# A change to a kernel

A Trainium2 kernel in raw Bass. Each change is traced through the code before it is run; then its result is given, and at the end why.

## The inputs

From the reference program:

~~~python
kernel_name = 'mk_sandwich_d1_jaxref_r8_e312d3'
~~~

The reference program's inputs, by name, type and shape:

~~~text
L0_attn_x: float32 [16, 256, 128]
L0_attn_W_qkv: float32 [128, 384]
L0_attn_b_qkv: float32 [384]
L0_attn_W_out: float32 [128, 128]
L0_attn_b_out: float32 [128]
L0_ffn_Wfc_s: float32 [128, 512]
L0_ffn_bfc_s: float32 [512]
L0_ffn_Wproj_s: float32 [512, 128]
L0_ffn_bproj_s: float32 [128]
L0_ffn_Wr: float32 [128, 8]
L0_ffn_Wfc: float32 [8, 128, 512]
L0_ffn_bfc: float32 [8, 512]
L0_ffn_Wproj: float32 [8, 512, 128]
L0_ffn_bproj: float32 [8, 128]
~~~

## The kernel

This version passes the check below. Parts that the changes do not touch are left out, as marked.

~~~python
import struct
from contextlib import ExitStack
import concourse.bass as bass
from concourse import mybir
ALU = mybir.AluOpType
ACT = mybir.ActivationFunctionType
F32 = mybir.dt.float32
BF16 = mybir.dt.bfloat16
F32R = mybir.dt.float32r
I32 = mybir.dt.int32
U32 = mybir.dt.uint32
AX_X = mybir.AxisListType.X
P = 128
D = 128
H, E = 16, 8
L = 256
TILES = 4
STEP = TILES * P
HID = 512
CH = HID // P
NE = 8
BLK = 256
# ... lines 23 to 32 left out
def sandwich_kernel(nc, x, w_qkv, b_qkv, w_out, b_out, wfc_s, bfc_s, wproj_s, bproj_s, wr, wfc, bfc, wproj,
# ... lines 34 to 36 left out
    TOKENS = x_rows.shape[0]
    NS = TOKENS // STEP
    NT = TOKENS // P
    PAIRS = 2 * TOKENS
    NB = PAIRS // BLK + NE - 1
    SPARE = NB - PAIRS // BLK
    COUNTED = NS - 2
    EARLY = -(-(2 * STEP * COUNTED - NE * (BLK - 1)) // BLK)
    LIST = TOKENS + BLK
    ROW = D + 1
    WROW = HID + CH * D + CH + D
    B1_AT = HID + CH * D
    B2_AT = B1_AT + CH
    PADS = NE + SPARE
    NBUF = 6
    CLOSED = 2 * NBUF
    CLOSES_AT = 3 * NBUF - 1
    assert NE <= CLOSED + 1 <= CLOSES_AT <= EARLY
    lists = nc.dram_tensor("expert_lists", [NE * LIST + SPARE * BLK, ROW], F32).ap()
    results = nc.dram_tensor("expert_results", [PAIRS + PADS * BLK, D], F32).ap()
    packed = nc.dram_tensor("packed_weights", [NE, P, WROW], F32).ap()
    with ExitStack() as ctx:
# ... lines 59 to 62 left out
        def sem(name):
            return ctx.enter_context(nc.semaphore(name))
# ... lines 65 to 67 left out
        before = sb("before", [P, P], BF16)
        ones_bf = sb("ones_bf", [P, P], BF16)
        keep = sb("keep", [P, 2 * STEP], BF16)
        iota8 = sb("iota8", [P, NE])
        list_base = sb("list_base", [P, NE])
        dest = sb("dest", [P, NS, 2, TILES], I32)
# ... lines 74 to 99 left out
        w1s_sb = sb("w1s_sb", [P, HID])
        w2s_sb = sb("w2s_sb", [P, CH, D])
        NBIAS = NE * CH + CH
# ... lines 103 to 112 left out
        b12 = sb("b12", [P, NE, CH + D])
        pads = sb("pads", [P, PADS, 2, ROW])
# ... lines 115 to 123 left out
        xn_t = early(STEP)
        e_qk = early(2, STEP)
        r_qk = early(2, STEP)
        qk0 = early(2, STEP)
        k1 = early(STEP)
        vdup = early(TILES, 2 * D)
        KV = sb("KV", [P, E, STEP])
        KC = early(STEP)
        pden = early(STEP)
        rden = sb("rden", [P, TILES, H])
        rden8 = early(TILES, E, H)
        qn = early(STEP)
        Z = sb("Z", [P, E, STEP])
        attn = early(TILES, D)
        rows_of_step = [sb(f"rows{n}", [P, 2, TILES, ROW]) for n in range(2)]
        xn2 = sb("xn2", [P, TILES, D])
        xt2 = sb("xt2", [P, STEP])
        hs = sb("hs", [P, CH, STEP])
# ... lines 142 to 155 left out
        pos_of_step = [sb(f"pos{n}", [P, 2 * TILES], I32) for n in range(2)]
# ... lines 157 to 169 left out
        bnum = sb("bnum", [1, NB, NE])
        past = sb("past", [1, NB, NE])
        pastj = sb("pastj", [1, NB, NE])
        b256 = sb("b256", [1, NB])
        tabf = sb("tabf", [1, 2 * NB + NE])
        table = sb("table", [1, 2 * NB], I32)
        ends = sb("ends", [1, NE], I32)
        kvz = [w[:].rearrange("p a t -> p (a t)") for w in (KV, Z)]
        wb = [kvz[n // 3][:, (n % 3) * WROW:(n % 3 + 1) * WROW] for n in range(NBUF)]
        xb = [sb(f"xb{n}", [P, 2, ROW]) for n in range(NBUF)]
        x_hi = [sb(f"x_hi{n}", [P, BLK], F32R) for n in range(2)]
        x_lo = [sb(f"x_lo{n}", [P, BLK], F32R) for n in range(2)]
        hb = [hs[:].rearrange("p c (n t) -> p n c t", n=2)[:, n] for n in range(2)]
        yb = [sb(f"yb{n}", [P, 2, D]) for n in range(NBUF)]
# ... lines 184 to 189 stand in the diff
        bV = [bank(f"bV{n}", [P, STEP]) for n in range(2)]
        bO = bank("bO", [P, STEP])
        bS = bank("bS", [P, STEP])
        bH = bank("bH", [P, STEP])
        ps_den, ps_lg, ps_rank = bB[:, 0:TILES * H], bS[:, 64:64 + TILES * NE], bS[:, 128:128 + TILES * NE]
# ... lines 195 to 200 stand in the diff
            consts setup_pe setup_dve
            ln0_mv ln0_rstd xn_ready t0_done xnt_ready q_mm k_mm v_mm q_read qk_read vdup_ready qk_ready k1_ready
            vt_done kv_prod kc_ready kv_sum p_ready den_done den_inv rden_ready exp_done qn_ready z_ready z1_ready out_done
            ln1_st ln1_mv ve0_ready ve1_ready ve2_ready pow0_done pow1_done pow2_done ln1_rstd attn_ready x1_ready ln2_st ln2_mv ln2_rstd ln0_st
            xn2_ready rows_ready t2_done xt2_ready
            fc_done w1s_hi w1s_lo xt2_rest xt2_lo gelu_done sh_done sh_read
            lg_done lg_read top_ready idx_ready hot_ready hot_both chosen_ready rank_done acc_red acc_ready
            place_ready placed_ready pos_ready scattered scattered_late
            pads_ready spare_in cnt_done cnt_read tab table_ready ends_ready tails_in
            blk_tp blk_xhi blk_whi blk_wlo blk_tr blk_fc blk_gelu blk_mm2 blk_yr
            half_mm2 half_yr diag_ready
            gate_exp gate_w fin_zero fin_sh fin_sum fin_st fin_mv fin_ve fin_pow fin_shift fin_n fin_done out_stored""".split()
        s = {n: sem(n) for n in names}
        wb_in = [sem(f"wb_in{n}") for n in range(NBUF)]
# ... lines 215 to 220 stand in the diff
        def over_blocks(eng, step, extra=0, first=1):
            def one(b, n, t):
                step(b, n, lambda k: t - (k > n))
            for b in range(first * NBUF):
                one(b, b % NBUF, b // NBUF)
            with eng.Fori(first, NB // NBUF) as t:
                for n in range(NBUF):
                    one(t * NBUF + n, n, t)
            for b in range(NB - NB % NBUF, NB + extra):
                one(b, b % NBUF, b // NBUF)
        def Xt(st, j):
            if isinstance(st, int):
                return X[:, TILES * st + j, :]
            return X[:, bass.ds(TILES * st + j, 1), :].rearrange("p o d -> p (o d)")
# ... lines 235 to 242 left out
        def second_set(i):
            return int(isinstance(i, int) and i == NS)
        def from_on(b, first):
            return not isinstance(b, int) or b >= first
        def store(sp, g):
            sp.wait_ge(s["fin_done"], g + 1)
            sp.dma_start(out_rows[g * STEP:(g + 1) * STEP, :].rearrange("(t p) d -> p t d", p=P),
                         SH[:, TILES * g:TILES * (g + 1)]).then_inc(s["out_stored"], 16)
        @block.sync
        def _(sp):
# ... lines 253 to 255 left out
            n = NE * CH
            sp.dma_start(bias_rows[0:n, :], bfc.rearrange("e (c p) -> (e c) p", p=P)).then_inc(s["bias_in"], 16)
            sp.dma_start(bias_rows[n:n + CH, :], bfc_s.rearrange("(c p) -> c p", p=P)).then_inc(s["bias_in"], 16)
# ... lines 259 to 264 left out
            sp.dma_start(w1s_sb[:], wfc_s).then_inc(s["w_rest"], 16)
            sp.dma_start(w2s_sb[:], wproj_s.rearrange("(c p) n -> p c n", p=P)).then_inc(s["w_rest"], 16)
            sp.dma_start(X[:, 2 * TILES:NT, :], xt(2 * TILES, NT)).then_inc(s["x_rest"], 16)
            sp.dma_start(b12[:, :, CH:CH + D], bproj.rearrange("(o e) d -> o e d", o=1).broadcast_to([P, NE, D])
                         ).then_inc(s["b2_in"], 16)
            for e in range(NE):
                sp.dma_start(packed[e, :, 0:HID], wfc[e]).then_inc(s["packed_w"], 16)
                sp.dma_start(packed[e, :, HID:B1_AT].rearrange("p (c n) -> p c n", c=CH),
# ... lines 273 to 275 left out
            sp.dma_start(packed[:, :, B1_AT:WROW].rearrange("e p n -> p e n"), b12[:]).then_inc(s["packed_b"], 16)
# ... lines 277 to 283 left out
            def close_list(e):
                if e == 0:
                    sp.wait_ge(s["ends_ready"], 1)
                at = sp.value_load(ends[0:1, e:e + 1], min_val=e * LIST, max_val=e * LIST + TOKENS)
                sp.dma_start(lists[bass.ds(at, BLK), :].rearrange("(c p) n -> p c n", p=P),
# ... lines 289 to 294 left out
            def load_block(b, n, turn):
                if isinstance(b, int) and b == CLOSES_AT:
                    lists_closed()
                who = sp.value_load(table[0:1, bass.ds(b, 1)], min_val=0, max_val=NE - 1)
                at = sp.value_load(table[0:1, bass.ds(b + NB, 1)], min_val=0,
                                   max_val=NE * LIST + (SPARE - 1) * BLK)
                if from_on(b, NBUF):
                    sp.wait_ge(s["blk_yr"], b - NBUF + 1)
                    alone(sp)
                if isinstance(b, int) and b == NBUF // 2:
                    sp.wait_ge(s["out_done"], NS)
                sp.dma_start(wb[n], packed[bass.ds(who, 1), :, :].rearrange("e p n -> p (e n)")
                             ).then_inc(wb_in[n], 16)
                if isinstance(b, int) and b == 0:
                    sp.wait_ge(s["scattered"], 16 * 2 * TILES * COUNTED)
                sp.dma_start(xb[n][:], lists[bass.ds(at, BLK), :].rearrange("(c p) n -> p c n", p=P)
                             ).then_inc(xb_in[n], 16)
                if isinstance(b, int) and CLOSED - NE < b <= CLOSED:
                    close_list(b - 1 - CLOSED + NE)
# ... lines 314 to 320 stand in the diff
            for g in range(NS - 1):
                store(sp, g)
            for half in range(2):
                j = TILES * (NS - 1) + 2 * half
                sp.wait_ge(s["fin_done"], NS + half)
                sp.dma_start(out_rows[j * P:(j + 2) * P, :].rearrange("(t p) d -> p t d", p=P),
                             SH[:, j:j + 2]).then_inc(s["out_stored"], 16)
            sp.wait_ge(s["out_stored"], 16 * (NS + 1))
        @block.gpsimd
        def _(pool):
            g = nc.gpsimd
            g.memset(bias_raw[:], 0.0).then_inc(s["consts"], 1)
            g.memset(bias3[:], 0.0)
            g.memset(ones3[:], 0.0)
# ... lines 335 to 353 left out
            def inv_std(which, count):
                pool.wait_ge(s[f"ln{which}_mv"], count)
                g.tensor_tensor(ve[:, which], mv[:, which, :, 1], ln_eps[:], ALU.add)
# ... lines 357 to 369 left out
            g.iota(dest[:], [[2 * STEP, NS], [1, 2], [2 * P, TILES]], base=0, channel_multiplier=2)
            g.iota(steps16[:], [[0, NE], [BLK, LIST // BLK - 1]], base=0, channel_multiplier=0,
                   allow_small_or_imprecise_dtypes=True)
            g.iota(bnum[:], [[1, NB], [0, NE]], base=0, channel_multiplier=0, allow_small_or_imprecise_dtypes=True)
            g.iota(b256[:], [[BLK, NB]], base=0, channel_multiplier=0,
                   allow_small_or_imprecise_dtypes=True).then_inc(s["consts"], 1)
            def fill_pads():
# ... lines 377 to 380 left out
                g.iota(pads[:].bitcast(I32)[:, :, :, D:ROW], [[BLK, PADS], [P, 2], [0, 1]], base=PAIRS,
                       channel_multiplier=1).then_inc(s["pads_ready"], 1)
            def scatters(i, first, last):
                if first == 0:
# ... lines 385 to 388 left out
                landed = s["scattered_late"] if isinstance(i, int) and i - 2 >= COUNTED else s["scattered"]
                for m in range(first, last):
# ... lines 391 to 393 left out
            def iteration(i, head, tail, nxt, routed):
# ... lines 395 to 398 left out
                if isinstance(i, int) and i == 0:
                    fill_pads()
                if tail:
                    pool.wait_ge(s["attn_ready"], i)
                    Xs = X[:, bass.ds(TILES * (i - 1), TILES), :]
                    g.tensor_tensor(Xs, Xs, attn[:], ALU.add).then_inc(s["x1_ready"], 1)
                    if not head:
                        scatters(i, 0, 1)
                    inv_std(2, i)
                if head and (nxt or not tail):
                    pool.wait_ge(s["kv_sum"], 4 * i + 1)
                    pool.wait_ge(s["qn_ready"], i + 1)
                    if from_on(i, 1):
                        pool.wait_ge(s["out_done"], i)
                    g.tensor_tensor(Z[:, 1], KV[:, 1], qn[:], ALU.mult).then_inc(s["z1_ready"], 1)
                if routed:
                    scatters(i, 0 if head else 1, 2 * TILES)
# ... lines 416 to 430 stand in the diff
                        in_=yb[n][:, c, :], in_offset=None).then_inc(blk_scat[n], 16)
            over_blocks(pool, scatter_block)
            for n in range(NS):
                m = n % 3
                pool.wait_ge(s["fin_mv"], n + 1)
                g.tensor_tensor(ve[:, m], mv[:, m, :, 1], ln_eps[:], ALU.add)
                g.tensor_tensor(neg_mean[:, m], mv[:, m, :, 0], minus_one[:], ALU.mult).then_inc(s["fin_ve"], 1)
                if n >= 3:
                    pool.wait_ge(s["fin_n"], n - 2)
                pool.wait_ge(s["fin_ve"], n + 1)
                g.tensor_tensor(rstd[:, m], ve[:, m], neg_half[:], ALU.pow).then_inc(s["fin_pow"], 1)
                pool.wait_ge(s["fin_pow"], n + 1)
                g.tensor_tensor(shift[:, m], neg_mean[:, m], rstd[:, m], ALU.mult).then_inc(s["fin_shift"], 1)
        @block.scalar
        def _(act):
# ... lines 446 to 468 left out
            def qk_maps(st, again):
# ... lines 470 to 475 left out
                act.wait_ge(s["k_mm"], st + 1)
                a.activation(e_qk[:, 1], bB[:], ACT.Exp, bias=bk_col[:])
                a.activation(r_qk[:, 1], bB[:], ACT.Relu, bias=bk_col[:]).then_inc(s["qk_read"], 1)
            def v_twice(st, again):
                act.wait_ge(s["v_mm"], st + 1)
                if again:
                    act.wait_ge(s["vt_done"], E * st)
                v = bA[:].rearrange("p (t d) -> p t d", t=TILES)
                a.activation(vdup[:, :, 0:D], v, ACT.Copy)
                a.activation(vdup[:, :, D:2 * D], v, ACT.Copy).then_inc(s["vdup_ready"], 1)
            ln0_apply(0, False)
            rows_to_project(0, False)
            act.wait_ge(s["setup_dve"], 3)
            qk_maps(0, False)
# ... lines 490 to 499 stand in the diff
                a.activation(SH[:, bass.ds(TILES * st, TILES), :], bA[:].rearrange("p (t d) -> p t d", t=TILES),
                             ACT.Copy).then_inc(s["sh_read"], 1)
            def rows_of(i):
                act.wait_ge(s["xn2_ready"], i - 1)
                if from_on(i, 3) and not second_set(i):
                    act.wait_ge(s["scattered"], 16 * 2 * TILES * (min(i - 2, COUNTED) if isinstance(i, int) else i - 2))
                rows = rows_of_step[second_set(i)]
                for k in range(2):
                    a.activation(rows[:, k, :, 0:D], xn2[:], ACT.Copy)
                dst = dest[:, i - 2] if isinstance(i, int) else \
                    dest[:, bass.ds(i - 2, 1)].rearrange("p o k t -> p (o k) t")
                a.activation(rows[:].bitcast(I32)[:, :, :, D:ROW].rearrange("p k t o -> p k (t o)"), dst, ACT.Copy
                             ).then_inc(s["rows_ready"], 1)
            def rest_of_x(i):
                if from_on(i, 3):
                    act.wait_ge(s["fc_done"], CH * (i - 2))
                act.wait_ge(s["xt2_rest"], i - 1)
                a.activation(xt2_lo[:], bT[:], ACT.Copy).then_inc(s["xt2_lo"], 1)
            def attention_out(i):
                if from_on(i, 2):
                    act.wait_ge(s["x1_ready"], i - 1)
                normal(1, lambda j: attn[:, j], lambda j: bO[:, j * D:(j + 1) * D], "attn_ready", i)
            def second_norm(i):
                if from_on(i, 2):
                    act.wait_ge(s["t2_done"], i - 1)
                    act.wait_ge(s["rows_ready"], i - 1)
                normal(2, lambda j: xn2[:, j], lambda j: Xt(i - 1, j), "xn2_ready", i)
            def second_input(i):
                act.wait_ge(s["t2_done"], i)
                a.activation(xt2[:], bT[:], ACT.Copy).then_inc(s["xt2_ready"], 1)
            def iteration(i, head, tail, nxt, routed):
# ... lines 531 to 539 stand in the diff
                    act.wait_ge(s["kc_ready"], i)
                a.activation(k1[:], qk0[:, 1], ACT.Copy, bias=FEAT_EPS).then_inc(s["k1_ready"], 1)
                if routed:
                    rest_of_x(i)
                    gelus(i - 2, 0, 3)
                if tail:
                    attention_out(i)
                act.wait_ge(s["den_inv"], i + 1)
                if from_on(i, 1):
                    act.wait_ge(s["exp_done"], i)
                a.activation(rden8[:], rden[:].unsqueeze(2).broadcast_to([P, TILES, E, H]), ACT.Copy
                             ).then_inc(s["rden_ready"], 1)
                if nxt:
                    ln0_apply(i + 1, True)
                if routed:
                    gelus(i - 2, 3, 4)
# ... lines 556 to 563 left out
                if tail:
                    second_norm(i)
                    act.wait_ge(s["t2_done"], i)
                    if from_on(i, 2):
                        act.wait_ge(s["fc_done"], CH * (i - 1))
# ... lines 569 to 571 left out
            def step(b, n, turn):
                at = b if isinstance(b, int) else -1
                if not isinstance(b, int) or b < NB:
                    act.wait_ge(wb_in[n], 16 * turn(0) + 16)
                    if from_on(b, 2):
                        act.wait_ge(s["blk_fc"], b - 1)
                    a.activation(w_hi[n % 2][:], wb[n][:, 0:HID], ACT.Copy).then_inc(s["blk_whi"], 1)
                if at == 0:
                    shared_out(NS - 2)
                if at == 1:
                    second_norm(NS)
                if from_on(b, 1):
                    m = (n - 1) % NBUF
                    act.wait_ge(s["blk_fc"], b)
                    if from_on(b, 3):
                        act.wait_ge(s["blk_mm2"], b - 2)
                    for c in range(CH):
                        ins = a.activation(hb[m % 2][:, c],
                                           blk_h[m % 2][c // 2][:, (c % 2) * BLK:(c % 2 + 1) * BLK],
                                           ACT.Gelu_apprx_tanh, bias=wb[m][:, B1_AT + c:B1_AT + c + 1])
                    ins.then_inc(s["blk_gelu"], 1)
                if at == 1:
                    second_input(NS)
                if at == 2:
                    rows_of(NS + 1)
                if at == 4:
                    act.wait_ge(s["idx_ready"], NS)
                    a.activation(gates[:, 1], gap[:], ACT.Exp).then_inc(s["gate_exp"], 1)
# ... lines 600 to 612 stand in the diff
                act.wait_ge(s["fin_shift"], n + 1)
                for j in range(TILES):
                    ins = a.activation(SH[:, TILES * n + j], fin_bank[n][:, j * D:(j + 1) * D], ACT.Identity,
                                       bias=shift[:, m, j:j + 1], scale=rstd[:, m, j:j + 1])
                    if j == TILES - 1 or (n == NS - 1 and j == 1):
                        ins.then_inc(s["fin_n"], 1)
        @block.tensor
        def _(pe):
            t = nc.tensor
            pe.wait_ge(s["consts"], 3)
            pe.wait_ge(s["bias_in"], 48)
            pe.wait_ge(s["setup_dve"], 1)
            t.transpose(bS[:, 0:NBIAS], bias_rows[:], ident[0:NBIAS, 0:NBIAS])
            t.transpose(bS[:, 64:67], bqkv_rows[:].rearrange("r e h -> r (e h)"), ident[0:3, 0:3]
# ... lines 627 to 629 left out
            def transposes(src, done):
                for j in range(TILES):
                    ins = t.matmul(bT[:, j * P:(j + 1) * P], src[:, j], ident[:], start=(j == 0), stop=True,
                                   is_transpose=True, skip_group_check=True)
                ins.then_inc(s[done], 1)
            def add_bias(bank, which):
                t.matmul(bank[:].rearrange("p (t d) -> p t d", t=TILES), ones3[:],
                         bias3[:, which].unsqueeze(1).broadcast_to([P, TILES, D]), start=True, stop=False,
                         skip_group_check=True)
            def ln0_transposes(st):
                pe.wait_ge(s["xn_ready"], st + 1)
                if from_on(st, 3):
                    pe.wait_ge(s["xt2_lo"], st - 2)
                transposes(xn, "t0_done")
            def project(st, again):
                pe.wait_ge(s["xnt_ready"], st + 1)
                if from_on(st, 3):
# ... lines 647 to 650 left out
                t.matmul(bB[:], w3[:, D:2 * D], xn_t[:], start=True, stop=True).then_inc(s["k_mm"], 1)
# ... lines 652 to 655 left out
                for j in range(TILES):
                    ins = t.matmul(bA[:, j * D:(j + 1) * D], xn_t[:, j * P:(j + 1) * P], w3[:, 2 * D:3 * D],
                                   start=False, stop=True, skip_group_check=True)
# ... lines 659 to 661 left out
            for d in range(E):
                dst = bV[d // 4][:, (d % 4) * D:(d % 4 + 1) * D]
# ... lines 664 to 669 left out
            def v_rotated(st, d, again):
                if again or d >= 2:
                    pe.wait_ge(s["kv_prod"], E * st + d - 1)
                for j in range(TILES):
                    ins = t.transpose(bV[d % 2][:, j * P:(j + 1) * P], vdup[:, j, d * H:d * H + D], ident[:])
# ... lines 675 to 679 left out
            def fc(st, c, again, bank=bH):
                if again or c >= 1:
                    pe.wait_ge(s["gelu_done"], CH * st + (c if bank is bH else 0))
# ... lines 683 to 686 left out
            def proj(st, c):
                pe.wait_ge(s["gelu_done"], CH * st + c + 1)
                for j in range(TILES):
                    ins = t.matmul(bA[:, j * D:(j + 1) * D], hs[:, c, j * P:(j + 1) * P], w2s_sb[:, c],
                                   start=False, stop=True, skip_group_check=True)
                if c == CH - 1:
                    ins.then_inc(s["sh_done"], 1)
            def proj_bias(st):
                if from_on(st, 1):
                    pe.wait_ge(s["sh_read"], st)
                add_bias(bA, 2)
            def out_part(st, part):
                pe.wait_ge(s["z_ready"], 4 * st + part + 1)
                if part == 1 and not (isinstance(st, int) and st == NS - 1):
                    pe.wait_ge(s["z1_ready"], st + 1)
                for d in ((0,), (1, 2, 3), (4, 5), (6, 7))[part]:
                    for j in range(TILES):
                        ins = t.matmul(bO[:, j * D:(j + 1) * D], Z[:, d, j * P:(j + 1) * P], wout_rot[:, d],
                                       start=False, stop=True, skip_group_check=True)
                if part == 3:
                    ins.then_inc(s["out_done"], 1)
            def logits(i):
                if from_on(i, 3):
                    pe.wait_ge(s["acc_ready"], i - 2)
                if isinstance(i, int) and i == NS:
                    pe.wait_ge(s["cnt_read"], 1)
                for j in range(TILES):
                    ins = t.matmul(ps_lg[:, j * NE:(j + 1) * NE], xt2[:, j * P:(j + 1) * P], wr_sb[:],
                                   start=True, stop=True)
                ins.then_inc(s["lg_done"], 1)
            def ranks(i):
                pe.wait_ge(s["chosen_ready"], i - 1)
                rk = ps_rank.rearrange("p (t e) -> p t e", t=TILES)
                t.matmul(ps_rank, before[:], chosen[:].rearrange("p t e -> p (t e)"), start=True,
                         stop=False, skip_group_check=True)
                for j in range(TILES - 1):
                    n = TILES - 1 - j
                    t.matmul(rk[:, j + 1:, :], ones_bf[:],
                             chosen[:, j, :].unsqueeze(1).broadcast_to([P, n, NE]), start=False, stop=False,
                             skip_group_check=True)
                t.matmul(rk, ones_bf[:], chosen_acc[:].unsqueeze(1).broadcast_to([P, TILES, NE]), start=False,
                         stop=True, skip_group_check=True).then_inc(s["rank_done"], 1)
            def rest_of_x(i):
                pe.wait_ge(s["xt2_ready"], i)
                t.matmul(bT[:], neg_ident[:], xt2_hi[:], start=False, stop=True, skip_group_check=True
                         ).then_inc(s["xt2_rest"], 1)
            def iteration(i, head, tail, nxt, routed):
                again = from_on(i, 1)
                ga = from_on(i, 3)
                if isinstance(i, int) and i == 2:
# ... lines 737 to 740 left out
                if not head:
# ... lines 742 to 747 left out
                    for c in range(CH):
                        fc(i - 2, c, True, spread_h[c])
                    ranks(i)
                    for c in range(CH):
# ... lines 752 to 761 left out
                if head:
                    pe.wait_ge(s["qk_read"], i + 1)
                    pe.wait_ge(s["p_ready"], i + 1)
                    t.matmul(ps_den, ones3[:], eps3[:].broadcast_to([P, TILES * H]), start=True, stop=False,
                             skip_group_check=True)
                    for j in range(TILES):
                        ins = t.matmul(ps_den[:, j * H:(j + 1) * H], pden[:, j * P:(j + 1) * P], head_ones[:],
                                       start=False, stop=True, skip_group_check=True)
# ... lines 770 to 781 left out
                if head:
                    pe.wait_ge(s["rden_ready"], i + 1)
                    for j in range(TILES):
                        ins = t.transpose(bB[:, j * P:(j + 1) * P],
# ... lines 786 to 821 left out
            def total():
                t.matmul(bS[:, 0:NE], ones_bf[:], chosen_acc[:], start=True, stop=False, skip_group_check=True)
                for j in range(TILES):
                    ins = t.matmul(bS[:, 0:NE], ones_bf[:], chosen[:, j, :], start=False, stop=True,
                                   skip_group_check=True)
                ins.then_inc(s["cnt_done"], 1)
            def rows_turned(b, n, turn):
                pe.wait_ge(xb_in[n], 16 * turn(0) + 16)
                if from_on(b, 2):
                    pe.wait_ge(s["blk_tr"], b - 1)
                if isinstance(b, int) and b == 2:
                    pe.wait_ge(s["xt2_ready"], NS)
                for c in range(2):
                    ins = t.transpose(blk_t[n % 2][:, c * P:(c + 1) * P], xb[n][:, c, 0:D], ident[:])
                ins.then_inc(s["blk_tp"], 1)
            def first_layer(b, n, turn):
                m = (n - 1) % NBUF
                pe.wait_ge(wb_in[m], 16 * turn(1) + 16)
                pe.wait_ge(s["blk_tr"], b)
                if from_on(b, 3):
                    pe.wait_ge(s["blk_gelu"], b - 2)
                if isinstance(b, int) and b == 2:
                    pe.wait_ge(s["sh_read"], NS - 1)
                pe.wait_ge(s["blk_wlo"], b)
                for c in range(CH):
                    w = [part[m % 2][:, c * P:(c + 1) * P] for part in (w_hi, w_lo)]
                    h = blk_h[m % 2][c // 2][:, (c % 2) * BLK:(c % 2 + 1) * BLK]
                    t.matmul(h, w[0], x_lo[m % 2][:], start=True, stop=False)
                    t.matmul(h, w[0], x_hi[m % 2][:], start=False, stop=False)
                    ins = t.matmul(h, w[1], x_hi[m % 2][:], start=False, stop=True)
                ins.then_inc(s["blk_fc"], 1)
            def second_layer(b, n):
                m = (n - 2) % NBUF
                pe.wait_ge(s["blk_gelu"], b - 1)
                if from_on(b, 4):
                    pe.wait_ge(s["blk_yr"], b - 3)
                if isinstance(b, int) and b == 2:
# ... lines 859 to 874 stand in the diff
                at = b if isinstance(b, int) else -1
                if at == 2:
                    first_layer(b, n, turn)
                    rows_turned(b, n, turn)
                    logits(NS + 1)
                    second_layer(b, n)
                    return
                if not isinstance(b, int) or b < NB:
                    rows_turned(b, n, turn)
                if from_on(b, 1) and (not isinstance(b, int) or b - 1 < NB):
                    first_layer(b, n, turn)
                if at == 1:
                    pe.wait_ge(s["blk_tr"], 1)
                    pe.wait_ge(s["xn2_ready"], NS)
                    transposes(xn2, "t2_done")
                if at == 3:
                    ranks(NS + 1)
                    total()
                if from_on(b, 2):
                    second_layer(b, n)
            over_blocks(pe, step, extra=2)
            def cleared(g):
                t.matmul(fin_bank[g][:].rearrange("p (t d) -> p t d", t=TILES), zeros[:],
                         zeros[:].unsqueeze(1).broadcast_to([P, TILES, D]), start=True, stop=False,
# ... lines 899 to 907 stand in the diff
                                       skip_group_check=True)
                ins.then_inc(s["fin_sum"], 1)
# ... lines 910 to 923 stand in the diff
                routed_in(g)
        @block.vector
        def _(dve):
            v = nc.vector
            def sums_of(which, src):
                for j in range(TILES):
                    ins = v.bn_stats(bst[:, which, j], src(j))
                ins.then_inc(s[f"ln{which}_st"], 1)
            def mean_var(which, count):
                dve.wait_ge(s[f"ln{which}_st"], count)
                alone(dve)
                for j in range(TILES):
                    ins = v.bn_aggr(mv[:, which, j], bst[:, which, j])
                ins.then_inc(s[f"ln{which}_mv"], 1)
# ... lines 938 to 946 left out
            v.tensor_reduce(head_ones[:], ident[:].rearrange("p (e h) -> p h e", e=E), AX_X, ALU.add)
# ... lines 948 to 956 left out
            v.tensor_copy(b12[:, :, 0:CH], bias_cols[:, 0:NE * CH].rearrange("p (e c) -> p e c", e=NE))
# ... lines 958 to 976 left out
            for half in range(2):
                ins = v.tensor_copy(wout_rot[:, 4 * half:4 * half + 4],
                                    bV[half][:].rearrange("p (a d) -> p a d", a=4))
            ins.then_inc(s["setup_dve"], 1)
            dve.wait_ge(s["x_second"], 16)
            def prod(i, d):
                if d == 1 and from_on(i, 1):
                    dve.wait_ge(s["z1_ready"], i)
                dve.wait_ge(s["vt_done"], E * i + d + 1)
                v.scalar_tensor_tensor(out=KV[:, d], in0=qk0[:, 1], scalar=FEAT_EPS, in1=bV[d % 2][:],
                                       op0=ALU.add, op1=ALU.mult).then_inc(s["kv_prod"], 1)
            def sums(i, part):
                dve.wait_ge(s["kv_prod"], E * i + 2 * part + 2)
                w = KV[:, 2 * part:2 * part + 2].rearrange("p a t -> p (a t)")
                v.tensor_tensor_scan(w, keep[:], w, 0.0, ALU.mult, ALU.add).then_inc(s["kv_sum"], 1)
            def zed(i, part):
# ... lines 993 to 996 left out
                first = 1 if part == 1 and isinstance(i, int) and i == NS - 1 else 2 * part
                n = 2 * part + 2 - first
                v.tensor_tensor(Z[:, first:first + n], KV[:, first:first + n],
                                qn[:].unsqueeze(1).broadcast_to([P, n, STEP]), ALU.mult).then_inc(s["z_ready"], 1)
# ... lines 1001 to 1024 left out
            def route_chosen(i):
                dve.wait_ge(s["hot_ready"], i - 1)
                if from_on(i, 3):
                    dve.wait_ge(s["rank_done"], i - 2)
                v.tensor_tensor(chosen[:], onehot[:, 0], onehot[:, 1], ALU.add).then_inc(s["chosen_ready"], 1)
            def route_sum(i):
                dve.wait_ge(s["chosen_ready"], i - 1)
                v.tensor_reduce(chosen_sum[:], chosen[:].rearrange("p t e -> p e t"), AX_X,
                                ALU.add).then_inc(s["acc_red"], 1)
            def route_place(i):
                dve.wait_ge(s["rank_done"], i - 1)
                v.tensor_tensor(place[:], ps_rank.rearrange("p (t e) -> p t e", t=TILES),
                                list_base[:].unsqueeze(1).broadcast_to([P, TILES, NE]),
                                ALU.add).then_inc(s["place_ready"], 1)
                if not isinstance(i, int) or i <= NS:
                    dve.wait_ge(s["acc_red"], i - 1)
                    v.tensor_tensor(chosen_acc[:], chosen_acc[:], chosen_sum[:], ALU.add
# ... lines 1042 to 1045 left out
            def route_pos(i):
                dve.wait_ge(s["placed_ready"], i - 1)
                if from_on(i, 3) and not second_set(i):
                    dve.wait_ge(s["scattered"], 16 * 2 * TILES * (min(i - 2, COUNTED) if isinstance(i, int) else i - 2))
                pos = pos_of_step[second_set(i)]
                with nc.allow_low_precision(reason="one term of each sum is a row number, the others are zero"):
                    v.tensor_reduce(pos[:], placed[:].rearrange("p k t e -> p (k t) e"), AX_X,
                                    ALU.add).then_inc(s["pos_ready"], 1)
# ... lines 1054 to 1065 left out
            def list_blocks(counts, compare):
                link(v.tensor_tensor(full16[:], counts.unsqueeze(2).broadcast_to([1, NE, M]), steps16[:], compare))
                link(v.tensor_reduce(nblk[:], full16[:], AX_X, ALU.add))
            def block_experts(first, last, ends_of):
                k = last - first
                link(v.tensor_tensor(past[:, 0:k], bnum[:, 0:k], ends_of.unsqueeze(1).broadcast_to([1, k, NE]),
                                     ALU.is_ge))
                link(v.tensor_reduce(tabf[:, first:last], past[:, 0:k], AX_X, ALU.add))
                link(v.tensor_scalar(tabf[:, first:last], tabf[:, first:last], float(NE - 1), None, ALU.min))
            def block_rows(first, last):
                k, at = last - first, tabf[:, NB + first:NB + last]
                link(v.tensor_tensor(pastj[:, 0:k], past[:, 0:k], jump[:].unsqueeze(1).broadcast_to([1, k, NE]),
                                     ALU.mult))
                link(v.tensor_reduce(at, pastj[:, 0:k], AX_X, ALU.add))
                link(v.scalar_tensor_tensor(out=at, in0=at, scalar=first_row[:], in1=b256[:, 0:k], op0=ALU.add,
                                            op1=ALU.add))
                v.tensor_copy(table[:, first:last], tabf[:, first:last])
                v.tensor_copy(table[:, NB + first:NB + last], at).then_inc(s["table_ready"], 1)
            def early_table():
                dve.wait_ge(s["cnt_read"], 1)
                link(v.tensor_scalar(cnt[:], cnt[:], -float(BLK), None, ALU.add))
                list_blocks(cnt[:], ALU.is_ge)
                link(v.tensor_tensor_scan(cum[:], one8[:], nblk[:], 0.0, ALU.mult, ALU.add))
# ... lines 1089 to 1091 left out
                link(v.tensor_scalar(jump[:], done[:, 0:NE], -float(BLK), float(LIST), ALU.mult, ALU.add))
                block_experts(0, EARLY, cum_done[:, 1:])
                block_rows(0, EARLY)
            def late_table(part):
# ... lines 1096 to 1098 left out
                if part == 2:
                    v.tensor_tensor(step_up[:], done[:, 1:], done[:, 0:NE], ALU.subtract)
                    v.tensor_scalar(first_row[:], done[:, 0:1], float(BLK), None, ALU.mult)
                    link(v.tensor_tensor_scan(cum[:], one8[:], nblk[:], 0.0, ALU.mult, ALU.add))
                    link(v.tensor_tensor(step_up[:], step_up[:], nblk[:], ALU.subtract))
                    link(v.tensor_scalar(jump[:], step_up[:], float(BLK), float(LIST), ALU.mult, ALU.add))
                if part == 3:
                    block_experts(EARLY, NB, cum[:])
                if part == 4:
                    block_rows(EARLY, NB)
            def iteration(i, head, tail, nxt, routed):
                again = from_on(i, 1)
                if isinstance(i, int) and i == 1:
                    dve.wait_ge(s["w1s_hi"], 1)
                    v.tensor_tensor(w1s_lo[:], w1s_sb[:], w1s_hi[:].bitcast(F32), ALU.subtract
# ... lines 1114 to 1123 left out
                if head:
# ... lines 1125 to 1127 left out
                    v.scalar_tensor_tensor(out=qk0[:], in0=e_qk[:], scalar=1.0, in1=r_qk[:], op0=ALU.min,
                                           op1=ALU.add).then_inc(s["qk_ready"], 1)
                if nxt:
                    if isinstance(i, int) and i == 1:
# ... lines 1132 to 1139 left out
                if head:
                    dve.wait_ge(s["k1_ready"], i + 1)
                    v.tensor_tensor_scan(KC[:], keep[:, 0:STEP], k1[:], 0.0, ALU.mult,
                                         ALU.add).then_inc(s["kc_ready"], 1)
# ... lines 1144 to 1146 left out
                    v.scalar_tensor_tensor(out=pden[:], in0=qk0[:, 0], scalar=FEAT_EPS, in1=KC[:], op0=ALU.add,
# ... lines 1148 to 1186 left out
                if head:
                    dve.wait_ge(s["exp_done"], i + 1)
                    v.scalar_tensor_tensor(out=qn[:], in0=qk0[:, 0], scalar=FEAT_EPS, in1=bB[:], op0=ALU.add,
# ... lines 1190 to 1209 left out
            def list_ends():
                dve.wait_ge(s["cnt_read"], 2)
                link(v.tensor_tensor(tabf[:, 2 * NB:2 * NB + NE], cnt[:], list_base[0:1, :], ALU.add))
                v.tensor_copy(ends[:], tabf[:, 2 * NB:2 * NB + NE]).then_inc(s["ends_ready"], 1)
            DIAG_LAG = 8
            LATE = 5
            def final_gates():
                dve.wait_ge(s["gate_exp"], 1)
                v.tensor_scalar(gates[:, 0], gates[:, 1], 1.0, None, ALU.add).then_inc(s["gate_w"], 1)
# ... lines 1219 to 1223 left out
            def both_gates(n):
                if isinstance(n, int):
# ... lines 1226 to 1231 left out
            def step(b, n, turn):
                if not isinstance(b, int) or b < NB:
                    dve.wait_ge(s["blk_tp"], b + 1)
                    if from_on(b, 2):
                        dve.wait_ge(s["blk_fc"], b - 1)
                    v.tensor_copy(x_hi[n % 2][:], blk_t[n % 2]).then_inc(s["blk_xhi"], 1)
                    dve.wait_ge(s["blk_whi"], b + 1)
                    v.tensor_tensor(w_lo[n % 2][:], wb[n][:, 0:HID], w_hi[n % 2][:].bitcast(F32), ALU.subtract
                                    ).then_inc(s["blk_wlo"], 1)
                    dve.wait_ge(s["blk_xhi"], b + 1)
                    v.tensor_tensor(x_lo[n % 2][:], blk_t[n % 2], x_hi[n % 2][:].bitcast(F32), ALU.subtract
                                    ).then_inc(s["blk_tr"], 1)
                if isinstance(b, int) and b == 2:
                    for part in (logits_in, route_top, route_hot, route_chosen):
                        part(NS + 1)
                if isinstance(b, int) and b == 3:
                    count(2)
                    route_place(NS + 1)
                    route_pos(NS + 1)
# ... lines 1251 to 1273 stand in the diff
                    late_table(b - LATE + 1)
                if isinstance(b, int) and b == LATE + 1:
                    final_gates()
                if not isinstance(b, int) or DIAG_LAG <= b < NT + DIAG_LAG:
                    both_gates(b - DIAG_LAG)
            over_blocks(dve, step, extra=2, first=2)
            def final_stats(g):
                dve.wait_ge(s["fin_sum"], g + 1)
                for j in range(TILES):
                    ins = v.bn_stats(bst[:, g % 3, j], fin_bank[g][:, j * D:(j + 1) * D])
                ins.then_inc(s["fin_st"], 1)
            def final_mean(g):
                dve.wait_ge(s["fin_st"], g + 1)
                if g >= 3:
# ... lines 1288 to 1291 left out
            def residual(g, first, last):
                a, b = TILES * g + first, TILES * g + last
                v.tensor_tensor(SH[:, a:b], SH[:, a:b], X[:, a:b], ALU.add).then_inc(s["fin_done"], 1)
# ... lines 1295 to 1308 left out
def kernel(**inputs):
# ... lines 1310 to 1323 left out
    return r.results[0]["out_0"]
~~~

## The check

Each version is built for the chip and then run in the instruction-level simulator with its race detector on. The run must end, and the outputs must be finite and agree with the reference within bounds. A version can fail by a data race, a semaphore race, a deadlock, NaN or inf, wrong values, a read of memory that it has not written, or a refusal by the build. The simulator fills memory that was never written with NaN and refuses most reads of bytes that still belong to an earlier tile.

## Change 1, to the kernel above

~~~diff
--- before.py
+++ after.py
@@ -184,6 +184,7 @@
         yrow = [sb(f"yrow{n}", [P, 2, 1], I32) for n in range(NBUF)]
         Y = [w.rearrange("p (n t k d) -> p n t k d", t=TILES, k=2, d=D) for w in kvz]
         PER_Y = Y[0].shape[1]
+        SPLIT = 1
         bT = bank("bT", [P, STEP])
         bA = bank("bA", [P, STEP])
         bB = bank("bB", [P, STEP])
@@ -195,6 +196,11 @@
         blk_t = [bT[:, 0:BLK], bH[:, 0:BLK]]
         blk_h = [[bV[0], bV[1]], [bA, bB]]
         blk_y = [bO, bS]
+        half_bank = [blk_y[(NB - 2) % 2], blk_y[(NB - 1) % 2]]
+        def y_bank(b, m):
+            return blk_y[m % 2]
+        late_h = [bH, bV[1], bV[0], bB]
+        CLEAR_ORDER = [0, 6, 3, 2, 1, 4, 5]
         spread_h = [bH, bV[0], bV[1], bB]
         fin_bank = [bT, bB, bV[0], bV[1], bO, bS, bH, bA]
         names = """waited x_first x_second x_rest w_first w_rest bias_in rows_in b2_in bias_parts packed_w packed_b
@@ -215,6 +221,7 @@
         xb_in = [sem(f"xb_in{n}") for n in range(NBUF)]
         blk_scat = [sem(f"blk_scat{n}") for n in range(NBUF)]
         y_in = [sem(f"y_in{n}") for n in range(NS)]
+        y_part = [sem(f"y_part{n}") for n in range(TILES)]
         block = ctx.enter_context(nc.Block())
         def alone(eng):
             eng.sem_inc(s["waited"], 1)
@@ -314,7 +321,13 @@
             over_blocks(sp, load_block, first=3)
             for n in range(NBUF):
                 sp.wait_ge(blk_scat[n], 32 * ((NB - n + NBUF - 1) // NBUF))
-            for g in range(NS):
+            for g in range(SPLIT):
+                for j in range(TILES):
+                    at = 2 * (g * STEP + j * P)
+                    sp.dma_start(Y[g // PER_Y][:, g % PER_Y, j].rearrange("p k d -> p (k d)"),
+                                 results[at:at + 2 * P, :].rearrange("(p k) d -> p (k d)", k=2)
+                                 ).then_inc(y_part[TILES * g + j], 16)
+            for g in range(SPLIT, NS):
                 sp.dma_start(Y[g // PER_Y][:, g % PER_Y].rearrange("p t k d -> p t (k d)"),
                              results[2 * g * STEP:2 * (g + 1) * STEP, :]
                              .rearrange("(t p k) d -> p t (k d)", p=P, k=2)).then_inc(y_in[g], 16)
@@ -416,15 +429,15 @@
             all_iterations(pool, iteration)
             scatters(NS + 1, 0, 2 * TILES)
             def scatter_block(b, n, turn):
-                last = isinstance(b, int) and b == NB - 1
+                last = isinstance(b, int) and b >= NB - 2
                 if last:
-                    pool.wait_ge(s["half_yr"], 1)
+                    pool.wait_ge(s["half_yr"], b - NB + 3)
                 else:
                     pool.wait_ge(s["blk_yr"], b + 1)
                     alone(pool)
                 for c in range(2):
                     if last and c:
-                        pool.wait_ge(s["blk_yr"], NB)
+                        pool.wait_ge(s["blk_yr"], b + 1)
                     g.indirect_dma_start(
                         out=results,
                         out_offset=bass.IndirectOffsetOnAxis(ap=yrow[n][:, c], axis=0),
@@ -490,10 +503,10 @@
             v_twice(0, False)
             act.wait_ge(s["w_rest"], 48)
             a.activation(w1s_hi[:], w1s_sb[:], ACT.Copy).then_inc(s["w1s_hi"], 1)
-            def gelus(st, first, last, spread=False):
+            def gelus(st, first, last, banks=(bH,) * CH):
                 for c in range(first, last):
                     act.wait_ge(s["fc_done"], CH * st + c + 1)
-                    a.activation(hs[:, c], (spread_h[c] if spread else bH)[:], ACT.Gelu_apprx_tanh,
+                    a.activation(hs[:, c], banks[c][:], ACT.Gelu_apprx_tanh,
                                  bias=bias_cols[:, NE * CH + c:NE * CH + c + 1]).then_inc(s["gelu_done"], 1)
             def shared_out(st):
                 act.wait_ge(s["sh_done"], st + 1)
@@ -531,9 +544,9 @@
                 if not head:
                     rest_of_x(i)
                     rows_of(i)
-                    gelus(i - 2, 0, 2, True)
+                    gelus(i - 2, 0, 2, spread_h)
                     attention_out(i)
-                    gelus(i - 2, 2, 4, True)
+                    gelus(i - 2, 2, 4, spread_h)
                     return
                 act.wait_ge(s["qk_ready"], i + 1)
                 if from_on(i, 1):
@@ -600,13 +613,13 @@
             over_blocks(act, step, extra=1)
             act.wait_ge(s["blk_mm2"], NB)
             def shared_in(g):
-                act.wait_ge(s["fin_zero"], g + 1)
+                act.wait_ge(s["fin_zero"], CLEAR_ORDER.index(g) + 1)
                 a.activation(fin_bank[g][:], SH[:, TILES * g:TILES * (g + 1)].rearrange("p t d -> p (t d)"),
                              ACT.Copy).then_inc(s["fin_sh"], 1)
             for c in range(CH):
-                gelus(NS - 1, c, c + 1)
-                shared_in(c)
-            for g in range(CH, NS - 1):
+                gelus(NS - 1, c, c + 1, late_h)
+                shared_in(CLEAR_ORDER[c])
+            for g in CLEAR_ORDER[CH:]:
                 shared_in(g)
             for n in range(NS):
                 m = n % 3
@@ -859,16 +872,18 @@
                     pe.wait_ge(s["attn_ready"], NS)
                 if isinstance(b, int) and b == 3:
                     pe.wait_ge(s["place_ready"], NS)
-                last = isinstance(b, int) and b == NB + 1
+                halves = isinstance(b, int) and b >= NB
                 for r in range(2):
-                    if last and r:
-                        pe.wait_ge(s["blk_yr"], NB - 1)
-                    bank_y = blk_y[(m + (r if last else 0)) % 2]
+                    if halves and r:
+                        pe.wait_ge(s["blk_yr"], b - 2)
+                    if isinstance(b, int) and b == NB + 1 and r == 0:
+                        pe.wait_ge(s["half_yr"], 1)
+                    bank_y = half_bank[r] if halves else y_bank(b, m)
                     for c in range(CH):
                         ins = t.matmul(bank_y[:, r * D:(r + 1) * D], hb[m % 2][:, c, r * P:(r + 1) * P],
                                        wb[m][:, HID + c * D:HID + (c + 1) * D],
-                                       start=(c == 0 and (last or r == 0)), stop=True, skip_group_check=True)
-                    if last and r == 0:
+                                       start=(c == 0 and (halves or r == 0)), stop=True, skip_group_check=True)
+                    if halves and r == 0:
                         ins.then_inc(s["half_mm2"], 1)
                 ins.then_inc(s["blk_mm2"], 1)
             def step(b, n, turn):
@@ -899,9 +914,12 @@
                          skip_group_check=True).then_inc(s["fin_zero"], 1)
             def routed_in(g):
                 if g < NS - 1:
-                    pe.wait_ge(s["fin_sh"], g + 1)
-                pe.wait_ge(y_in[g], 16)
-                for j in range(TILES):
+                    pe.wait_ge(s["fin_sh"], CLEAR_ORDER.index(g) + 1)
+                if g >= SPLIT:
+                    pe.wait_ge(y_in[g], 16)
+                for j in range(TILES):
+                    if g < SPLIT:
+                        pe.wait_ge(y_part[TILES * g + j], 16)
                     for k in range(2):
                         ins = t.matmul(fin_bank[g][:, j * D:(j + 1) * D], diag[:, TILES * g + j, k],
                                        Y[g // PER_Y][:, g % PER_Y, j, k], start=False, stop=True,
@@ -910,14 +928,14 @@
             pe.wait_ge(s["blk_tr"], NB)
             proj_bias(NS - 1)
             for c in range(CH):
-                if c:
-                    pe.wait_ge(s["gelu_done"], CH * (NS - 1) + c)
-                t.matmul(bH[:], w1s_sb[:, c * P:(c + 1) * P], xt2[:], start=True, stop=True
+                t.matmul(late_h[c][:], w1s_sb[:, c * P:(c + 1) * P], xt2[:], start=True, stop=True
                          ).then_inc(s["fc_done"], 1)
-                cleared(c)
+            cleared(0)
+            pe.wait_ge(s["blk_yr"], NB)
+            for c in range(CH):
                 proj(NS - 1, c)
-            pe.wait_ge(s["blk_yr"], NB)
-            for g in range(CH, NS - 1):
+                cleared(CLEAR_ORDER[c + 1])
+            for g in CLEAR_ORDER[CH + 1:]:
                 cleared(g)
             pe.wait_ge(s["diag_ready"], NT)
             for g in range(NS):
@@ -1251,23 +1269,22 @@
                     list_ends()
                 if from_on(b, 2):
                     m = (n - 2) % NBUF
-                    if isinstance(b, int) and b == NB + 1:
-                        dve.wait_ge(s["half_mm2"], 1)
-                        dve.wait_ge(blk_scat[m], 32 * turn(2))
-                        v.tensor_copy(yrow[m][:], xb[m][:].bitcast(I32)[:, :, D:ROW])
-                        v.tensor_tensor(yb[m][:, 0], blk_y[m % 2][:, 0:D], wb[m][:, B2_AT:WROW],
-                                        ALU.add).then_inc(s["half_yr"], 1)
+                    halves = isinstance(b, int) and b >= NB
+                    if halves:
+                        dve.wait_ge(s["half_mm2"], b - NB + 1)
                     else:
                         dve.wait_ge(s["blk_mm2"], b - 1)
-                        if from_on(b, NBUF + 2):
-                            dve.wait_ge(blk_scat[m], 32 * turn(2))
-                        v.tensor_copy(yrow[m][:], xb[m][:].bitcast(I32)[:, :, D:ROW])
-                    if isinstance(b, int) and b == NB + 1:
-                        dve.wait_ge(s["blk_mm2"], NB)
-                        v.tensor_tensor(yb[m][:, 1], blk_y[(m + 1) % 2][:, D:2 * D], wb[m][:, B2_AT:WROW],
+                    if from_on(b, NBUF + 2):
+                        dve.wait_ge(blk_scat[m], 32 * turn(2))
+                    v.tensor_copy(yrow[m][:], xb[m][:].bitcast(I32)[:, :, D:ROW])
+                    if halves:
+                        v.tensor_tensor(yb[m][:, 0], half_bank[0][:, 0:D], wb[m][:, B2_AT:WROW],
+                                        ALU.add).then_inc(s["half_yr"], 1)
+                        dve.wait_ge(s["blk_mm2"], b - 1)
+                        v.tensor_tensor(yb[m][:, 1], half_bank[1][:, D:2 * D], wb[m][:, B2_AT:WROW],
                                         ALU.add).then_inc(s["blk_yr"], 1)
                     else:
-                        v.tensor_tensor(yb[m][:], blk_y[m % 2][:, 0:2 * D].rearrange("p (r d) -> p r d", r=2),
+                        v.tensor_tensor(yb[m][:], y_bank(b, m)[:, 0:2 * D].rearrange("p (r d) -> p r d", r=2),
                                         wb[m][:, B2_AT:WROW].unsqueeze(1).broadcast_to([P, 2, D]),
                                         ALU.add).then_inc(s["blk_yr"], 1)
                 if isinstance(b, int) and LATE <= b < LATE + 4:
~~~

### Trace

1. Hunks in order.
 - SPLIT = 1.
 - `half_bank`, `y_bank`, `late_h`, `CLEAR_ORDER`: new names over existing banks.
 - `y_part`: four semaphores.
 - Sync: group 0 of Y loads as four DMAs on `y_part`; the rest stay on `y_in`.
 - Pool: the last two blocks scatter by halves on `half_yr` and `blk_yr`.
 - Scalar: `gelus` takes a bank list; `rows_of`'s neighbours pass `spread_h`; `shared_in` waits by index in CLEAR_ORDER, and its loop order follows.
 - Tensor: `second_layer` splits two blocks over two banks; `routed_in` waits on `fin_sh` by index and on `y_part`; the tail's shared MLP goes to four banks, and the clears are reordered.
 - Vector: the last two blocks are read by halves.

2. Numbers. CLEAR_ORDER holds groups 0 to 6 and `fin_bank` has eight banks, so NS = 8. Then TOKENS = 4096, PAIRS = 8192, NB = 32 + 7 = 39. COUNTED = 6, and EARLY = ceil((6144 - 2040)/256) = 17 = CLOSES_AT, which satisfies the assert. `over_blocks` makes b = 36..40 Python integers with t = 6, so `halves` is true only at b = 39 and 40 (blocks 37 and 38). `half_bank` = [blk_y[37 % 2], blk_y[38 % 2]] = [bS, bO].

3. Does the tensor engine overwrite a y bank that is still unread? At b = 39, m = 1. `pe.wait_ge(s["blk_yr"], b - 3)` is 36, so block 35 in bS has been read, and r = 0 writes bS. For r = 1 the wait is `b - 2` = 37: block 36, which sat in bO (m = 0), has been read. At b = 40, m = 2: `half_yr` >= 1 says block 37's first half has left bS, and r = 1 waits `blk_yr` >= 38, so its second half has left bO. Each write meets a finished read, so no bank is shared with the vector engine at that time.

4. Start flags: `start=(c == 0 and (halves or r == 0))`. Each half sits alone in its bank with its own start. The PSUM page of the Trainium skill says a start clears the whole bank's bits over the written quadrants; at b = 40 bS holds only data already read, and likewise bO. Sums stay intact.

5. Vector side. b = 39: `half_mm2` >= 1, then `blk_scat[1]` >= 32 * turn(2). Here n = 3, so turn(2) = 6, i.e. 192, which is blocks 1, 7, 13, 19, 25, 31 at 32 each. It reads bS[:, 0:D], increments `half_yr`, waits `blk_mm2` >= 38 (blocks 0..37), reads bO[:, D:2D], and raises `blk_yr` to 38. b = 40: `half_mm2` >= 2, `blk_scat[2]` >= 192, `blk_mm2` >= 39, `blk_yr` 39. Columns agree with `bank_y[:, r * D:(r + 1) * D]`. yrow is written before `half_yr`, on the same engine.

6. Could this handshake lock? The tensor engine at b = 39, r = 1 needs the vector engine's step 38, which needs `blk_mm2` >= 37 from tensor step 38, already issued. That vector step's earlier copies need `blk_tp` 39 and `blk_whi` 39; tensor step 38 and scalar step 38 give them. Tensor at b = 40 needs `half_yr` 1; vector step 39 needs only `half_mm2` 1 and old scatters. Its second half needs `blk_mm2` 38, which the tensor engine raises before b = 40. The chain has no cycle.

7. Pool. b = 37 waits `half_yr` >= 37 - 39 + 3 = 1, and c = 1 waits `blk_yr` >= 38. b = 38 waits 2 and then 39. Both halves add 16, so `blk_scat` totals still meet the sync waits: n = 0..2 reach 32 * 7, n = 3..5 reach 32 * 6. Each of `half_yr` and `half_mm2` has one incrementing engine, so thresholds cannot be met by a foreign increment.

8. Y loads. KV and Z are [P, 4096], PER_Y = 4. For j, `at` = 256 j and rows `(p k)` map to p with k inner, the same placement as `(t p k)`. Destination Y[0][:, 0, j] is 256 contiguous elements per partition, [128, 256] on both sides. These bytes overlap wb[0], whose last reader is covered by the blk_scat waits ahead of the loop. `routed_in(0)` waits `y_part[j]` before chunk j; groups 1..7 wait `y_in[g]`. Every chunk is gated.

9. Tail banks. Before it the tensor engine has passed `blk_gelu` >= 39 (b = 40), so bV0 and bV1 (block 38) and bA and bB (block 37) are read. `blk_tr` >= 39 frees bT and bH. The four matmuls go to bH, bV1, bV0, bB without the removed gelu waits. Those waits protected the reuse of bH; each bank is now used once. `proj_bias` writes bA after `sh_read` >= 7, a free bank. So is anything lost with the removed waits? The scalar gelus also write hs, which hb aliases; `act.wait_ge(s["blk_mm2"], NB)` stands before them, so block 38's reads are over.

10. Clears. `cleared(0)` takes bT, free after `blk_tr`. Then `proj(7, c)` waits `gelu_done` >= 28 + c + 1 and the clear of CLEAR_ORDER[c + 1] follows: c = 0 group 6 = bH, late_h[0]; c = 1 group 3 = bV1, late_h[1]; c = 2 group 2 = bV0, late_h[2]; c = 3 group 1 = bB, late_h[3]. Each bank is cleared after exactly the gelu that read it. Then groups 4 and 5 (bO, bS) follow `blk_yr` >= 39. All seven groups are cleared once.

11. Scalar against tensor. Clears come in the order 0, 6, 3, 2, 1, 4, 5, so `fin_zero` >= index + 1 is right. Scalar: gelu 0, shared_in(0) (count 1, raised before any proj), gelu 1, shared_in(6) (count 2, after proj 0, which needs only gelu 0), gelu 2, shared_in(3) (after proj 1), gelu 3, shared_in(2) (after proj 2), then 1, 4, 5. The tensor engine never needs a gelu that stands behind a shared_in waiting on it. The `fc_done` thresholds 29..32 are met at once by the four matmuls.

12. Does accumulation on scalar-written data hold? The PSUM page says scalar writes leave the bits alone and later matmuls add where a bit is set. `cleared` writes the whole bank with start, setting bits, before `shared_in` copies SH; `routed_in` uses start=False. For group g it waits `fin_sh` >= index + 1, and scalar increments in the same order. Group 7 stays in bA behind its own proj, in issue order on the tensor engine.

13. SH: shared_in(g) reads before the final Identity writes group g, since `fin_shift` follows `fin_sum`, which follows that `fin_sh`. Group 1 waits count 5, which is its position, so no group is read late. Operands are legal: the banks are f32, gelu reads PSUM, and pool touches no PSUM. Semaphores grow by four, and the visible total is under the 256 on the core, of which some are reserved.

14. Weighing: no fault was found. The riskiest new access is the tensor engine's block 38 write into bS while the vector engine may be reading block 37 there; `pe.wait_ge(s["half_yr"], 1)` closes it. Next is the bank-order match of `late_h` and CLEAR_ORDER, closed by proj's gelu wait. The forecast is that the version passes.

Verdict before the run: it passes the check (chance of passing: 93 in 100).

### Result

The version passed the check. It also gave the right result on a Trainium2 chip.

## Why change 1 passed

A near version failed with a semaphore race:

~~~text
SemaphoreRace: PE (I-3675) waits for semaphore $234 y_in0 >= 16, which can be met by SP (I-1102) (incremented it to 16) and also by SP (I-1105) (incremented it to 64): on hardware the wait may pass after either.
~~~

From that version to this one:

~~~diff
--- before.py
+++ after.py
@@ -222,4 +222,5 @@
         blk_scat = [sem(f"blk_scat{n}") for n in range(NBUF)]
         y_in = [sem(f"y_in{n}") for n in range(NS)]
+        y_part = [sem(f"y_part{n}") for n in range(TILES)]
         block = ctx.enter_context(nc.Block())
         def alone(eng):
@@ -326,5 +327,5 @@
                     sp.dma_start(Y[g // PER_Y][:, g % PER_Y, j].rearrange("p k d -> p (k d)"),
                                  results[at:at + 2 * P, :].rearrange("(p k) d -> p (k d)", k=2)
-                                 ).then_inc(y_in[g], 16)
+                                 ).then_inc(y_part[TILES * g + j], 16)
             for g in range(SPLIT, NS):
                 sp.dma_start(Y[g // PER_Y][:, g % PER_Y].rearrange("p t k d -> p t (k d)"),
@@ -919,5 +920,5 @@
                 for j in range(TILES):
                     if g < SPLIT:
-                        pe.wait_ge(y_in[g], 16 * (j + 1))
+                        pe.wait_ge(y_part[TILES * g + j], 16)
                     for k in range(2):
                         ins = t.matmul(fin_bank[g][:, j * D:(j + 1) * D], diag[:, TILES * g + j, k],
~~~

The easiest place to break is the split of group 0's load into four DMAs, all issued by SP with no wait between them. Each now has its own semaphore, through `.then_inc(y_part[TILES * g + j], 16)`, and PE waits `pe.wait_ge(y_part[TILES * g + j], 16)` before it uses chunk j. Only that chunk's load can meet that wait.

The near version sent all four to `y_in[g]` and waited for `16 * (j + 1)`. The message says `y_in0 >= 16` can be met by I-1102 (to 16) and also by I-1105 (to 64). These are likely the loads of j = 0 and j = 3, since 4 × 16 = 64.

The deciding rule is in the DMA page of the Trainium skill: a DMA's engines finish independently, each adding 1, so two DMAs in flight on one semaphore can fill a count before the first has landed. The page asks for one semaphore per in-flight slot. By that page the near version could multiply stale Y bytes on a chip; not run there.

The other new handshakes also hold. `half_yr` and `blk_yr` order the bank reuse for blocks 37 and 38, and each clear of a `late_h` bank follows the `proj` wait for the gelu that read it.

The trace in hindsight. Step 8 decided the place the near version broke: it paired each chunk with its `y_part` wait. It stopped at "Every chunk is gated", without saying why four semaphores are needed; the near version's chunks had waits too. Step 14 ranked the `half_yr` bank reuse as riskiest, and no run shows that breaking.

The recount gives NS = 8, NB = 39, `half_bank` = [bS, bO], clear positions 1 to 7 and `blk_scat` 192. Step 13's visible total is 146 semaphores, but the message numbers `y_in0` as $234, so consecutive numbering would put the last `y_part` at 245: less room than the count suggests.

The passes settle the build, and that the waits left out of print caused no failure in these runs.

To carry over. When one DMA load is split into several that are in flight together, check that each piece the consumer waits for separately has its own semaphore; rising thresholds on a shared one, short of the full count, do not show which piece has landed.
